# A change to a kernel

A Trainium2 kernel in raw Bass. Each change is traced through the code before it is run; then its result is given, and at the end why.

## The inputs

From the reference program:

~~~python
kernel_name = 'mk_cond_seq_d2_seqx_r4_04b5e0'
~~~

The reference program's inputs, by name, type and shape:

~~~text
x: float32 [2, 1024, 256]
cond_1024: float32 [2, 256]
mask_BxS_bk1: bool [2, 1024]
L0_cond_qkv_w: float32 [768, 256]
L0_cond_qkv_b: float32 [768]
L0_cond_proj_w: float32 [256, 256]
L0_cond_proj_b: float32 [256]
L0_cond_fc1_w: float32 [1024, 256]
L0_cond_fc1_b: float32 [1024]
L0_cond_fc2_w: float32 [256, 1024]
L0_cond_fc2_b: float32 [256]
L0_cond_ada_w: float32 [1536, 256]
L0_cond_ada_b: float32 [1536]
L1_cond_ln_g: float32 [256]
L1_cond_ln_b: float32 [256]
L1_cond_Wg: float32 [256, 256]
L1_cond_bg: float32 [256]
L1_cond_Wb: float32 [256, 256]
L1_cond_bb: float32 [256]
L1_cond_Wqkv: float32 [768, 256]
L1_cond_bqkv: float32 [768]
L1_cond_Wp: float32 [256, 256]
L1_cond_bp: float32 [256]
L1_cond_W1: float32 [1024, 256]
L1_cond_b1: float32 [1024]
L1_cond_W2: float32 [256, 1024]
L1_cond_b2: float32 [256]
~~~

## The kernel

This version passes the check below. Parts that the changes do not touch are left out, as marked.

~~~python
import math
from contextlib import ExitStack
import concourse.bass as bass
from concourse import mybir
ALU = mybir.AluOpType
ACT = mybir.ActivationFunctionType
AX = mybir.AxisListType
F32 = mybir.dt.float32
BF16 = mybir.dt.bfloat16
U8 = mybir.dt.uint8
P = 128
B, N, C = 2, 1024, 256
H, HD = 16, 16
MLP = 4 * C
TT = N // P
CC = C // P
HG = 4
GROUPS = H // HG
QW = 512
QH = N // QW
TQ = QW // P
KT = N // P
ITEMS = GROUPS * QH
FC = MLP // P
TB = 4
BW = N // TB
LAYERS = 2
UNITS = LAYERS * B
EPS = (1e-6, 1e-5)
GELU_SCALE = (2.0 / math.pi) ** 0.5
GELU_CUBE = 0.044715
MASKED = -float(2 ** 30)
PARTS_Q = (0, 0, 0, 1, 1, 2)
PARTS_K = (0, 1, 2, 0, 1, 0)
ROW_MASK = len(PARTS_Q) * HD
ROW_MAX = ROW_MASK + 1
ROWS = ROW_MAX + 3
VW = HD + 1
CW = 32
SLOTS = 3
COLS = dict(qk0=0, qk1=4, fc1=8, mod=16, lng=28, lnb=30)
NCOLS = 32
ROWV = ("v0", "v1", "proj0", "proj1", "fc2", "gate_msa", "gate_mlp", "gamma", "beta", "ln_g", "ln_b")
def schedule():
    plan = []
    def norm(u, k):
        return [[("stats", u, k, 0)], [("stats", u, k, 1)],
                *[[("xn", u, k, th)] + [("lnT", u, k, th, cc) for cc in range(CC)] for th in range(2)]]
    def before(u):
        steps = [*norm(u, 0), *[[("qk", u, j), ("qk", u, j + 1)] for j in (0, 4, 2, 6)]]
        steps[-1].append(("bias_in", u, 0))
        return steps
    def after(u):
        def half(th):
            return [[("opT", u, th, cc) for cc in range(CC)], [("proj", u, t) for t in range(4 * th, 4 * th + 4)]]
        if u >= B:
            return [*half(0), [("stats", u, 1, 0)], *half(1), [("stats", u, 1, 1)], *[[("fin", u, t)] for t in range(TT)]]
        n = norm(u, 1)
        steps = [*half(0), n[0], *half(1), *n[1:]]
        steps[-1].append(("bias_in", u, 1))
        for tb in range(TB):
            f = [[("fc1", u, tb, k)] for k in range(4)]
            g = [[("tanh", u, tb, k)] for k in range(4)]
            o = [[("gelu", u, tb, k)] for k in range(4)]
            steps += [f[0] + f[1], g[0] + g[1], o[0] + o[1] + f[2] + f[3], g[2] + g[3], o[2] + o[3],
                      [("fc2", u, tb, 0), ("fc2", u, tb, 1)]]
        return steps
    def scores_max(u, i, m):
        u, i = u + i // ITEMS, i % ITEMS
        return [("smax", u, i, m)] if u < UNITS else []
    def after_max(kind, u, i):
        u, i = u + i // ITEMS, i % ITEMS
        return [(kind, u, i)] if u < UNITS else []
    plan += [("mod",)] + [("rows", b, k) for b in range(B) for k in range(4)]
    for steps in before(0):
        plan += steps
    plan += [("load", 0, 0), ("load", 0, 1), ("load", 0, 2)]
    side = [[("v", 0, t)] for t in range(TT)] + before(1)
    for s in range(16):
        for k in range(4):
            plan += scores_max(0, s // 8, 4 * (s % 8) + k)
            if k % 2:
                plan += side.pop(0) if side else []
        if s == 7:
            plan += [("neg", 0, 0)]
        if s == 10:
            plan += [("mrow", 0, 0)]
    plan += [("neg", 0, 1)]
    for steps in side:
        plan += steps
    for u in range(UNITS):
        side = [[]] + (after(u - 1) if u > 0 else []) + (before(u + 1) if 0 < u < UNITS - 1 else [])
        for i in range(ITEMS):
            for s in range(KT):
                plan += [("st", u, i, s, 0), ("st", u, i, s, 1)]
                plan += scores_max(u, i + 2, 4 * s)
                plan += [("st", u, i, s, 2), ("st", u, i, s, 3)]
                plan += scores_max(u, i + 2, 4 * s + 1)
                if s > 0:
                    plan.append(("pv", u, i, s - 1))
                elif i > 0:
                    plan += [("pv", u, i - 1, KT - 1), ("evac", u, i - 1)]
                elif u > 0:
                    plan += [("pv", u - 1, ITEMS - 1, KT - 1), ("evac", u - 1, ITEMS - 1)]
                plan += scores_max(u, i + 2, 4 * s + 2)
                if u > 0 and i == 0 and s == 0:
                    plan.append(("v", u, KT - 1))
                if i == ITEMS - 1 and s > 0 and u + 1 < UNITS:
                    plan.append(("v", u + 1, s - 1))
                if side:
                    plan += side.pop(0)
                plan += scores_max(u, i + 2, 4 * s + 3)
                if s == 1 and u * ITEMS + i > 0:
                    plan.append(("oT", *divmod(u * ITEMS + i - 1, ITEMS)))
                if s == 2:
                    plan += after_max("mrow", u, i + 1)
                if s == 7:
                    plan += after_max("neg", u, i + 2)
                if (i, s) == (0, 1) and u > 0:
                    plan.append(("load", u, 2))
                if (i, s) == (2, 1):
                    plan.append(("load", u, 3))
                if (i, s) == (5, 3) and u + 1 < UNITS:
                    plan.append(("load", u + 1, 0))
                if (i, s) == (6, 1) and u + 1 < UNITS:
                    plan.append(("load", u + 1, 1))
        assert not side
    u = UNITS - 1
    plan += [("pv", u, ITEMS - 1, KT - 1), ("evac", u, ITEMS - 1), ("oT", u, ITEMS - 1)]
    for steps in after(u):
        plan += steps
    return plan
def taker(e):
    kind = e[0]
    if kind in ("mod", "rows", "v", "oT", "proj", "fc2"):
        return "dve"
    if kind == "qk":
        return "dve" if e[1] // B == 0 and e[2] < 4 else "act"
    if kind in ("lnT", "mrow", "opT", "fc1"):
        return "act"
    return None
def build(nc, x, cT, mask, adaT, WgT, WbT, qkvT0, qkvT1, projT0, projT1, fc1T, fc2T, cols, rows, out):
    plan = schedule()
    jobs, taken = {}, {"dve": 0, "act": 0}
    order = []
    for e in plan:
        if (w := taker(e)) is not None:
            taken[w] += 1
            jobs[e] = (len(order), w, taken[w])
            order.append(e)
    def count(kind, *before):
        n = 0
        for e in plan:
            if e[0] == kind:
                n += 1
                if e == (kind, *before):
                    return n
        raise ValueError((kind, before))
    counts = {}
# ... lines 160 to 162 left out
        counts[e] = seen[e[0]]
    scratch = nc.dram_tensor("qk_parts", (2, 2, 3, C, N), BF16, kind="Internal").ap()
    mask_rows = nc.dram_tensor("mask_rows", (3, 2, N), BF16, kind="Internal").ap()
    with ExitStack() as ctx:
        def sb(name, shape, dt=F32):
            return ctx.enter_context(nc.sbuf_tensor(name, shape, dt))
        def bank(name):
            return ctx.enter_context(nc.psum_tensor(name, [P, 512], F32))
        def sem(name):
            return ctx.enter_context(nc.semaphore(name))
# ... lines 173 to 181 left out
        qs = [sb(f"qs{i}", [P, HG, N], BF16) for i in range(SLOTS)]
        ks = [sb(f"ks{i}", [P, HG, N], BF16) for i in range(SLOTS)]
        va = sb("va", [P, KT, H, VW])
        prob = sb("prob", [P, 2, HG, QW])
        mx = sb("mx", [P, 2, HG * TQ, 2])
        negm = sb("negm", [P, 2, HG * TQ])
        mpart = sb("mpart", [P, 2, 3, HG * TQ], BF16)
        mrow = sb("mrow", [3 * HG, 2, QW], BF16)
# ... lines 190 to 192 left out
        oT = sb("oT", [P, CC, N])
# ... lines 194 to 200 left out
        col = sb("col", [P, NCOLS])
# ... lines 202 to 205 left out
        l1c = sb("l1c", [P, 4, B])
        cs = sb("cs", [P, CC, B])
        sig = sb("sig", [P, 2, CC, B])
        sc = sb("sc", [P, CC, B])
        vq = sb("vq", [P, B, N], BF16)
        idf = sb("idf", [P, P])
        idb = sb("idb", [P, P], BF16)
        wada = prob[:, :, :, :].rearrange("p a h q -> p (a h q)")[:, 0:CC * 6 * C].rearrange("p (k n) -> p k n", k=CC)
        gef = ge[:, :, :].rearrange("p f t -> p (f t)")
        wg = gef[:, 0:512].rearrange("p (k n) -> p k n", k=CC)
        wb = gef[:, 512:1024].rearrange("p (k n) -> p k n", k=CC)
        scB = gef[:, 1024:1536].rearrange("p (k b n) -> p k b n", k=CC, b=B)
        cB = gef[:, 1536:2048].rearrange("p (k b n) -> p k b n", k=CC, b=B)
        m8 = xn[:, :, :].rearrange("p t c -> p (t c)").bitcast(U8)[:, 0:B * N].rearrange("p (b n) -> p b n", b=B)
        mk8 = xn[:, :, :].rearrange("p t c -> p (t c)").bitcast(U8)[0:B, B * N:(B + 1) * N]
        mk = otok[:, :, :].rearrange("p t c -> p (t c)").bitcast(BF16)[0:3, 0:2 * N].rearrange("p (s n) -> p s n", s=2)
        A = [bank(f"A{i}") for i in range(3)]
        acc = bank("acc")
        M = [bank(f"M{i}") for i in range(2)]
        J = [bank(f"J{i}") for i in range(2)]
        s_x = [sem(f"s_x{b}") for b in range(B)]
        s_small = sem("s_small")
        s_ada = sem("s_ada")
        s_w = {n: sem(f"s_w_{n}") for n in ("qkv0", "qkv1", "proj0", "proj1", "fc1", "fc2")}
        s_id = sem("s_id")
        s_const = sem("s_const")
        s_ones = sem("s_ones")
        s_act0 = sem("s_act0")
        s_dve0 = sem("s_dve0")
        s_mask = sem("s_mask")
        s_acc = sem("s_acc")
# ... lines 237 to 246 left out
        rstd_done = sem("rstd_done")
# ... lines 248 to 253 left out
        exp_done = sem("exp_done")
        pv_done = sem("pv_done")
        acc_out = sem("acc_out")
        mx_full = sem("mx_full")
        mx_out = sem("mx_out")
        neg_done = sem("neg_done")
        mpart_done = sem("mpart_done")
# ... lines 261 to 267 left out
        block = ctx.enter_context(nc.Block())
        def slot(u, g):
            return (u * GROUPS + g) % SLOTS
        def loads(u, g):
            return (u * GROUPS + g) // SLOTS + 1
        def item(u, i):
            return u * ITEMS + i
        def wait_bank(eng, e):
            n = jobs[e][0]
            if n >= 2:
                _, w, c = jobs[order[n - 2]]
                eng.wait_ge(job_out[w], c)
            return J[n % 2]
        def job_ready(eng, e):
            eng.wait_ge(job_full, jobs[e][0] + 1)
            return J[jobs[e][0] % 2]
        def job_taken(eng, e):
            _, w, c = jobs[e]
            eng.wait_ge(job_out[w], c)
        LOADS = 2 * len(PARTS_Q) + 2
        @block.sync
        def _(sp):
            for b in range(B):
                if b == 1:
                    sp.dma_start(wada, adaT.rearrange("(k p) n -> p k n", p=P)).then_inc(s_ada, 16)
                    sp.dma_start(wg, WgT.rearrange("(k p) n -> p k n", p=P)).then_inc(s_ada, 16)
                    sp.dma_start(wb, WbT.rearrange("(k p) n -> p k n", p=P)).then_inc(s_ada, 16)
                sp.dma_start(xs[:, b * TT:(b + 1) * TT, :], x[b].rearrange("(t p) c -> p t c", p=P)).then_inc(s_x[b], 16)
            for name, dst, src, k in (("qkv0", wqkv[0], qkvT0, CC), ("proj0", wproj[0], projT0, CC), ("fc1", wfc1, fc1T, CC),
                                      ("fc2", wfc2, fc2T, FC), ("qkv1", wqkv[1], qkvT1, CC), ("proj1", wproj[1], projT1, CC)):
                sp.dma_start(dst[:, :, :], src.rearrange("(k p) n -> p k n", p=P)).then_inc(s_w[name], 16)
            def store_parts(u, j):
                n = counts[("qk", u, j)]
                sp.wait_ge(parts_done, n)
                if u >= 2 and j == 0:
                    for g in range(GROUPS):
                        sp.wait_ge(loaded[slot(u - 2, g)], 16 * LOADS * loads(u - 2, g))
                side, cc, th = j // 4, j // 2 % 2, j % 2
                dst = scratch[u % 2, side, :, cc * P:(cc + 1) * P, th * 512:(th + 1) * 512]
                sp.dma_start(dst.rearrange("r c n -> c r n"), parts[:, (n - 1) % 2, :, :]).then_inc(stored[(n - 1) % 2], 16)
            def load_group(u, g):
                s = slot(u, g)
                jn = counts[("qk", u, 5 if g < 2 else 7)]
                for k in range(2):
                    sp.wait_ge(stored[k], 16 * (jn // 2))
                n = u * GROUPS + g
                if n >= SLOTS:
                    pu, pg = divmod(n - SLOTS, GROUPS)
                    sp.wait_ge(st_full, counts[("st", pu, 2 * pg + 1, 7, 3)])
                    sp.wait_ge(mx_full, counts[("smax", pu, 2 * pg + 1, 31)])
                rows_h = slice(g * HG * HD, (g + 1) * HG * HD)
                for dst, side, which in ((qs[s], 0, PARTS_Q), (ks[s], 1, PARTS_K)):
                    for r, part in enumerate(which):
                        sp.dma_start(dst[r * HD:(r + 1) * HD, :, :],
                                     scratch[u % 2, side, part, rows_h, :].rearrange("(h d) n -> d h n", d=HD)).then_inc(loaded[s], 16)
                kind = u if u < B else 2
                for side, dst in enumerate((qs[s], ks[s])):
                    sp.dma_start(dst[ROW_MASK:ROW_MASK + 1, :, :],
                                 mask_rows[kind:kind + 1, side:side + 1, :].to_broadcast([1, HG, N])).then_inc(loaded[s], 16)
            def put_max(u, i):
                e = ("mrow", u, i)
                job_taken(sp, e)
                s, qh = slot(u, i // 2), i % 2
                k = item(u, i) % 2
                for part in range(3):
                    sp.dma_start(qs[s][ROW_MAX + part:ROW_MAX + part + 1, :, qh * QW:(qh + 1) * QW],
                                 mrow[part * HG:(part + 1) * HG, k, :]).then_inc(mrow_in[k], 16)
            sp.wait_ge(s_mask, 1)
            sp.dma_start(mask_rows, mk).then_inc(s_mrows, 16)
# ... lines 337 to 349 left out
            for k in range(4):
                sp.wait_ge(s_out[k], 16 * B * TT // 4)
        @block.tensor
        def _(pe):
            def mod():
                pe.wait_ge(s_dve0, 1)
                pe.wait_ge(s_ada, 48)
                bank_ = wait_bank(pe, ("mod",))
                chunks = [(wada, sc, m) for m in (0, 1, 2, 3, 6, 7, 8, 9)] + [(wg, cs, 0), (wg, cs, 1), (wb, cs, 0), (wb, cs, 1)]
                for n, (w, v, m) in enumerate(chunks):
                    for k in range(CC):
                        mm = pe.matmul(bank_[:, n * B:(n + 1) * B], w[:, k, m * P:(m + 1) * P], v[:, k, :],
                                       start=(k == 0), stop=(k == CC - 1))
                mm.then_inc(job_full, 1)
            def rows_(b, n):
                bank_ = wait_bank(pe, ("rows", b, n))
                w, v = ((wada[:, :, 2 * C:3 * C], scB), (wada[:, :, 5 * C:6 * C], scB), (wg, cB), (wb, cB))[n]
                for k in range(CC):
                    mm = pe.matmul(bank_[:, 0:C], v[:, k, b, :], w[:, k, :], start=(k == 0), stop=(k == CC - 1))
                mm.then_inc(job_full, 1)
            def lnT(e):
                _, u, k, th, cc = e
                bank_ = wait_bank(pe, e)
                pe.wait_ge(xn_done, 4 * counts[("xn", u, k, th)])
                for t in range(4):
                    mm = pe.transpose(bank_[:, t * P:(t + 1) * P], xn[:, t, cc * P:(cc + 1) * P], idf[:, :])
                mm.then_inc(job_full, 1)
            def qk(e):
                _, u, j = e
                side, cc, th = j // 4, j // 2 % 2, j % 2
                bank_ = wait_bank(pe, e)
                pe.wait_ge(s_w[f"qkv{u // B}"], 16)
                job_taken(pe, ("lnT", u, 0, th, CC - 1))
                for k in range(CC):
                    mm = pe.matmul(bank_[:, :], wqkv[u // B][:, k, side * C + cc * P:side * C + (cc + 1) * P],
                                   hT[:, k, th * 512:(th + 1) * 512], start=(k == 0), stop=(k == CC - 1))
                mm.then_inc(job_full, 1)
            def v(e):
                _, u, t = e
                bank_ = wait_bank(pe, e)
                for k in range(CC):
                    mm = pe.matmul(bank_[:, 0:C], hT[:, k, t * P:(t + 1) * P], wqkv[u // B][:, k, 2 * C:3 * C],
                                   start=(k == 0), stop=(k == CC - 1))
                mm.then_inc(job_full, 1)
            def smax(e):
                _, u, i, m = e
                n = counts[e]
                h, qt, kh = m // 8, m // 2 % 4, m % 2
                s, q0 = slot(u, i // 2), (i % 2) * QW + qt * P
                if m == 0:
                    pe.wait_ge(loaded[s], 16 * LOADS * loads(u, i // 2))
                if n > 2:
                    pe.wait_ge(mx_out, n - 2)
                pe.matmul(M[(n - 1) % 2][:, :], qs[s][0:ROW_MAX, h, q0:q0 + P], ks[s][0:ROW_MAX, h, kh * 512:(kh + 1) * 512],
                          start=True, stop=True).then_inc(mx_full, 1)
            def mrow_(e):
                bank_ = wait_bank(pe, e)
                k = item(e[1], e[2]) % 2
                pe.wait_ge(mpart_done, item(e[1], e[2]) + 1)
                for t in range(TQ):
                    mm = pe.matmul(bank_[0:3 * HG, t * P:(t + 1) * P],
                                   mpart[:, k, :, :].rearrange("p r (h t) -> p (r h) t", t=TQ)[:, :, t], idb[:, :],
                                   start=True, stop=True)
                mm.then_inc(job_full, 1)
            def st(e):
                _, u, i, s, h = e
                n = counts[e]
                sl, q0 = slot(u, i // 2), (i % 2) * QW
                if s == 0 and h == 0:
                    k = item(u, i)
                    pe.wait_ge(mrow_in[k % 2], 48 * (k // 2 + 1))
                if n > 3:
                    pe.wait_ge(exp_done, n - 3)
                pe.matmul(A[(n - 1) % 3][:, :], ks[sl][0:ROWS, h, s * P:(s + 1) * P], qs[sl][0:ROWS, h, q0:q0 + QW],
                          start=True, stop=True).then_inc(st_full, 1)
            def pv(e):
                _, u, i, s = e
                n = counts[e]
                pe.wait_ge(exp_done, HG * n)
                if i == 0:
                    job_taken(pe, ("v", u, s))
                if s == 0:
                    if item(u, i) > 0:
                        pe.wait_ge(acc_out, item(u, i))
                    else:
                        pe.wait_ge(s_acc, 1)
                for h in range(HG):
                    mm = pe.matmul(acc[h * CW:h * CW + VW, :], va[:, s, (i // 2) * HG + h, :], prob[:, (n - 1) % 2, h, :],
                                   start=(s == 0), stop=(s == KT - 1), skip_group_check=True)
                mm.then_inc(pv_done, 1)
            def oT_(e):
                bank_ = wait_bank(pe, e)
                n = item(e[1], e[2])
                pe.wait_ge(acc_out, n + 1)
                for t in range(TQ):
                    mm = pe.transpose(bank_[:, t * P:(t + 1) * P], oraw[:, n % 2, t * P:(t + 1) * P], idf[:, :])
                mm.then_inc(job_full, 1)
            def opT(e):
                _, u, th, cc = e
                bank_ = wait_bank(pe, e)
                job_taken(pe, ("oT", u, ITEMS - 2 + th))
                for t in range(4):
                    mm = pe.transpose(bank_[:, t * P:(t + 1) * P], otok[:, 4 * th + t, cc * P:(cc + 1) * P], idf[:, :])
                mm.then_inc(job_full, 1)
            def proj(e):
                _, u, t = e
                bank_ = wait_bank(pe, e)
                pe.wait_ge(s_w[f"proj{u // B}"], 16)
                job_taken(pe, ("opT", u, t // 4, CC - 1))
                for k in range(CC):
                    mm = pe.matmul(bank_[:, 0:C], oT[:, k, t * P:(t + 1) * P], wproj[u // B][:, k, :],
                                   start=(k == 0), stop=(k == CC - 1))
                mm.then_inc(job_full, 1)
            def fc1(e):
                _, u, tb, f2 = e
                bank_ = wait_bank(pe, e)
                pe.wait_ge(s_w["fc1"], 16)
                job_taken(pe, ("lnT", u, 1, tb // 2, CC - 1))
                for f in range(2):
                    for k in range(CC):
                        c0 = (2 * f2 + f) * P
                        mm = pe.matmul(bank_[:, f * BW:(f + 1) * BW], wfc1[:, k, c0:c0 + P], hT[:, k, tb * BW:(tb + 1) * BW],
                                       start=(k == 0), stop=(k == CC - 1))
                mm.then_inc(job_full, 1)
            def fc2(e):
                _, u, tb, t = e
                bank_ = wait_bank(pe, e)
                pe.wait_ge(s_w["fc2"], 16)
                pe.wait_ge(gelu_done, counts[("gelu", u, tb, FC // 2 - 1)])
                for f in range(FC):
                    mm = pe.matmul(bank_[:, 0:C], ge[:, f, t * P:(t + 1) * P], wfc2[:, f, :], start=(f == 0), stop=(f == FC - 1))
                mm.then_inc(job_full, 1)
            pe.wait_ge(s_id, 2)
            does = dict(lnT=lnT, qk=qk, v=v, smax=smax, mrow=mrow_, st=st, pv=pv, oT=oT_, opT=opT, proj=proj, fc1=fc1, fc2=fc2)
            for e in plan:
                if e[0] == "mod":
                    mod()
                elif e[0] == "rows":
                    rows_(e[1], e[2])
                elif e[0] in does:
                    does[e[0]](e)
        @block.scalar
        def _(act):
            act.dma_start(cs[:, :, :], cT.rearrange("(k p) b -> p k b", p=P)).then_inc(s_small, 16)
            act.dma_start(col[:, :], cols).then_inc(s_small, 16)
            act.dma_start(row[:, :, :], rows.rearrange("(o r) c -> o r c", o=1).to_broadcast([P, len(ROWV), C])).then_inc(s_small, 16)
            act.dma_start(mk8, mask).then_inc(s_small, 16)
            act.dma_start(m8, mask.rearrange("(o b) n -> o b n", o=1).to_broadcast([P, B, N])).then_inc(s_small, 16)
            act.wait_ge(s_small, 80)
            act.activation(sig[:, 0, :, :], cs[:, :, :], ACT.Exp, scale=-1.0).then_inc(s_act0, 1)
            def lnT(e):
                _, u, k, th, cc = e
                if u == 0 and k == 0:
                    act.wait_ge(s_modc, 1)
                if u < B:
                    a, b_ = modc[:, 4 * k + 2 + cc, u % B:u % B + 1], modc[:, 4 * k + cc, u % B:u % B + 1]
                else:
                    a, b_ = l1c[:, cc, u % B:u % B + 1], l1c[:, 2 + cc, u % B:u % B + 1]
                bank_ = job_ready(act, e)
                act.activation(hT[:, cc, th * 512:(th + 1) * 512], bank_[:, :], ACT.Identity, bias=b_, scale=a).then_inc(job_act, 1)
            def qk(e):
                _, u, j = e
                n = counts[e]
                side, cc = j // 4, j // 2 % 2
                c0 = COLS[f"qk{u // B}"] + 2 * side + cc
                bank_ = job_ready(act, e)
                if n > 2:
                    act.wait_ge(parts_done, n - 2)
                act.activation(qf[:, (n - 1) % 2, :], bank_[:, :], ACT.Identity, bias=col[:, c0:c0 + 1]).then_inc(job_act, 1)
            def mrow_(e):
                k = item(e[1], e[2])
                bank_ = job_ready(act, e)
                if k >= 2:
                    act.wait_ge(mrow_in[k % 2], 48 * (k // 2))
                act.activation(mrow[:, k % 2, :], bank_[0:3 * HG, :], ACT.Identity).then_inc(job_act, 1)
            def st(e):
                _, u, i, s, h = e
                n = counts[e]
                step = (n - 1) // HG
                act.wait_ge(st_full, n)
                if step >= 2:
                    act.wait_ge(pv_done, step - 1)
                act.activation(prob[:, step % 2, h, :], A[(n - 1) % 3][:, :], ACT.Exp).then_inc(exp_done, 1)
            def evac(e):
                n = item(e[1], e[2])
                act.wait_ge(pv_done, KT * (n + 1))
                if n >= 2:
                    job_taken(act, ("oT", *divmod(n - 2, ITEMS)))
                act.activation(oraw[:, n % 2, :], acc[:, :], ACT.Identity).then_inc(acc_out, 1)
            def opT(e):
                _, u, th, cc = e
                bank_ = job_ready(act, e)
                act.activation(oT[:, cc, th * 512:(th + 1) * 512], bank_[:, :], ACT.Identity).then_inc(job_act, 1)
            def fc1(e):
                _, u, tb, f2 = e
                bank_ = job_ready(act, e)
                if u == 0 and tb == 0 and f2 == 0:
                    act.wait_ge(s_rows, 1)
                if tb > 0:
                    act.wait_ge(job_full, jobs[("fc2", u, tb - 1, 1)][0] + 1)
                n = counts[e]
                if n > 2:
# ... lines 552 to 557 left out
            def tanh(e):
                n = counts[e]
                g = gi[:, (n - 1) % 2, :, :]
                act.wait_ge(cube_done, n)
                act.activation(g, g, ACT.Tanh, scale=GELU_SCALE).then_inc(tanh_done, 1)
            does = dict(lnT=lnT, mrow=mrow_, st=st, evac=evac, opT=opT, fc1=fc1, tanh=tanh)
            for e in plan:
                if e[0] in does:
                    does[e[0]](e)
                elif e[0] == "qk" and taker(e) == "act":
                    qk(e)
        @block.vector
        def _(dve):
            own = [0]
            def link(ins):
                own[0] += 1
                ins.then_inc(dve_self, 1)
                dve.wait_ge(dve_self, own[0])
            R = {n: row[:, k, :] for k, n in enumerate(ROWV)}
            dve.wait_ge(s_act0, 1)
            link(dve.tensor_scalar(sig[:, 1, :, :], sig[:, 0, :, :], 1.0, None, ALU.add))
            link(dve.reciprocal(sig[:, 0, :, :], sig[:, 1, :, :]))
            link(dve.tensor_tensor(sc[:, :, :], cs[:, :, :], sig[:, 0, :, :], ALU.mult))
            dve.tensor_copy(scB, sc[:, :, :].rearrange("p k (b o) -> p k b o", o=1).to_broadcast([P, CC, B, P]))
            dve.tensor_copy(cB, cs[:, :, :].rearrange("p k (b o) -> p k b o", o=1).to_broadcast([P, CC, B, P])).then_inc(s_dve0, 1)
            dve.memset(acc[:, :], 0.0).then_inc(s_acc, 1)
            link(dve.memset(mk[:, 0, :], 1.0))
            link(dve.memset(mk[:, 1, :], 0.0))
            dve.tensor_copy(mk[0:B, 0, :], mk8)
            dve.tensor_scalar(mk[0:B, 1, :], mk8, -1.0, -MASKED, ALU.add, ALU.mult).then_inc(s_mask, 1)
            link(dve.tensor_scalar(vq[:, :, :], m8, float(HD) ** -0.5, None, ALU.mult))
            def mod():
                bank_ = job_ready(dve, ("mod",))
                bias = col[:, COLS["mod"]:COLS["mod"] + 12].rearrange("p (n o) -> p n o", o=1).to_broadcast([P, 12, B])
                own[0] += 0
                dve.tensor_tensor(modc[:, :, :], bank_[:, 0:12 * B].rearrange("p (n b) -> p n b", b=B), bias, ALU.add).then_inc(job_dve, 1)
                dve.wait_ge(job_dve, jobs[("mod",)][2])
                link(dve.tensor_scalar(modc[:, 2:4, :], modc[:, 2:4, :], 1.0, None, ALU.add))
                link(dve.tensor_scalar(modc[:, 6:8, :], modc[:, 6:8, :], 1.0, None, ALU.add))
                for cc in range(CC):
                    g, b_ = (col[:, COLS[n] + cc:COLS[n] + cc + 1] for n in ("lng", "lnb"))
                    dve.tensor_scalar(l1c[:, cc, :], modc[:, 8 + cc, :], g, None, ALU.mult)
                    link(dve.tensor_scalar(l1c[:, 2 + cc, :], modc[:, 8 + cc, :], b_, None, ALU.mult))
                dve.tensor_tensor(l1c[:, 2:4, :], l1c[:, 2:4, :], modc[:, 10:12, :], ALU.add).then_inc(s_modc, 1)
            def rows_(b, n):
# ... lines 603 to 605 left out
                dve.tensor_tensor(gate[:, b, n, :], bank_[:, 0:C], R[name], ALU.add).then_inc(job_dve, 1)
                dve.wait_ge(job_dve, jobs[e][2])
                if n < 2:
                    link(dve.tensor_tensor(gbias[:, b, n, :], gate[:, b, n, :], R[("proj0", "fc2")[n]], ALU.mult))
                if n == 1:
                    link(dve.tensor_scalar(gate[:, b, n, :], gate[:, b, n, :], 0.5, None, ALU.mult))
                if n == 3:
# ... lines 613 to 616 left out
                    if b == B - 1:
                        dve.memset(rec[:, :, :, :], 0.0).then_inc(s_rows, 1)
            def stats(e):
                _, u, k, th = e
                b = u % B
                if k == 0 and u < B:
                    dve.wait_ge(s_x[b], 16)
                for t in range(4 * th, 4 * th + 4):
                    i = dve.bn_stats(stat[:, t, :], xs[:, b * TT + t, :])
                link(i)
                for t in range(4 * th, 4 * th + 4):
                    i = dve.bn_aggr(mv[:, t, :], stat[:, t, :])
                i.then_inc(stats_done, 1)
                dve.wait_ge(stats_done, counts[e])
            def xn_(e):
                _, u, k, th = e
                dve.wait_ge(rstd_done, counts[("stats", u, k, th)])
                n = counts[e]
                if n > 1:
                    prev = [p for p in plan[:plan.index(e)] if p[0] == "lnT"][-1]
                    dve.wait_ge(job_full, jobs[prev][0] + 1)
                if th == 0 and (before := sum(p[0] == "fin" for p in plan[:plan.index(e)])):
                    for k4 in range(4):
                        dve.wait_ge(s_out[k4], 16 * before // 4)
                for t in range(4):
                    tt = 4 * th + t
                    dve.tensor_scalar(xn[:, t, :], xs[:, (u % B) * TT + tt, :], mv[:, tt, 0:1], rstd[:, 1, tt:tt + 1],
                                      ALU.subtract, ALU.mult).then_inc(xn_done, 1)
            def qk(e):
                _, u, j = e
                n = counts[e]
                cc, th = j // 2 % 2, j % 2
                c0 = COLS["qk0"] + cc
                bank_ = job_ready(dve, e)
                if n > 2:
                    dve.wait_ge(parts_done, n - 2)
                dve.scalar_tensor_tensor(out=qf[:, (n - 1) % 2, :], in0=bank_[:, :], scalar=col[:, c0:c0 + 1],
                                         in1=vq[:, u, th * 512:(th + 1) * 512], op0=ALU.add, op1=ALU.mult).then_inc(job_dve, 1)
            def v(e):
                _, u, t = e
                bank_ = job_ready(dve, e)
                if u > 0:
                    dve.wait_ge(pv_done, counts[("pv", u - 1, ITEMS - 1, t)])
                dve.tensor_tensor(va[:, t, :, 0:HD], bank_[:, 0:C].rearrange("p (h d) -> p h d", h=H),
                                  R[f"v{u // B}"].rearrange("p (h d) -> p h d", h=H), ALU.add).then_inc(job_dve, 1)
            def smax(e):
                _, u, i, m = e
                n = counts[e]
                dve.wait_ge(mx_full, n)
                dve.tensor_reduce(mx[:, item(u, i) % 2, m // 2, m % 2:m % 2 + 1], M[(n - 1) % 2][:, :], AX.X, ALU.max).then_inc(mx_out, 1)
            def neg(e):
                k = item(e[1], e[2])
                dve.wait_ge(mx_out, counts[("smax", e[1], e[2], 31)])
                if k >= 2:
                    dve.wait_ge(mpart_done, k - 1)
                dve.tensor_reduce(negm[:, k % 2, :], mx[:, k % 2, :, :], AX.X, ALU.max, negate=True).then_inc(neg_done, 1)
                dve.wait_ge(neg_done, k + 1)
            def oT_(e):
                _, u, i = e
                k = item(u, i)
                bank_ = job_ready(dve, e)
                o = bank_[:, :].rearrange("p (t h w) -> p t h w", t=TQ, w=CW)
# ... lines 679 to 682 left out
                g, qh = i // 2, i % 2
                if i < 2 and u > 0:
                    dve.wait_ge(job_full, jobs[("opT", u - 1, i, CC - 1)][0] + 1)
                dst = otok[:, qh * TQ:(qh + 1) * TQ, g * HG * HD:(g + 1) * HG * HD].rearrange("p t (h d) -> p t h d", h=HG)
                dve.tensor_tensor(dst, o[:, :, :, 0:HD], r.rearrange("p t (h o) -> p t h o", o=1).to_broadcast([P, TQ, HG, HD]),
                                  ALU.mult).then_inc(job_dve, 1)
            def residual(e, t, k):
# ... lines 690 to 694 left out
                if u < B:
                    link(dve.tensor_tensor(tmp[:, t % 2, :], bank_[:, 0:C], gate[:, u % B, k, :], ALU.mult))
                    dve.tensor_tensor(xt, tmp[:, t % 2, :], xt, ALU.add).then_inc(job_dve, 1)
                else:
                    dve.tensor_tensor(xt, bank_[:, 0:C], xt, ALU.add).then_inc(job_dve, 1)
                if t % 4 == 3:
                    dve.wait_ge(job_dve, jobs[e][2])
            def gelu(e):
                _, u, tb, f2 = e
                n = counts[e]
                dve.wait_ge(tanh_done, n)
                y = ge[:, 2 * f2:2 * f2 + 2, :]
                dve.scalar_tensor_tensor(out=y, in0=gi[:, (n - 1) % 2, :, :], scalar=1.0, in1=y, op0=ALU.add,
                                         op1=ALU.mult).then_inc(gelu_done, 1)
            def fin(e):
                _, u, t = e
                b = u % B
                k = t % 4
                n = counts[e]
                if t == 0:
                    dve.wait_ge(rstd_done, counts[("stats", u, 1, 1)])
                if n > 4:
                    dve.wait_ge(s_out[k], 16 * ((n - 1) // 4))
                    dve.wait_ge(fin_x, n - 4)
                link(dve.tensor_scalar(xn[:, k, :], xs[:, b * TT + t, :], mv[:, t, 0:1], rstd[:, 1, t:t + 1], ALU.subtract, ALU.mult))
                link(dve.tensor_tensor(xn[:, k, :], xn[:, k, :], gate[:, b, 2, :], ALU.mult))
                link(dve.tensor_tensor(xn[:, k, :], xn[:, k, :], gate[:, b, 3, :], ALU.add))
                dve.tensor_tensor(xn[:, k, :], xn[:, k, :], xs[:, b * TT + t, :], ALU.add).then_inc(fin_x, 1)
            does = dict(stats=stats, xn=xn_, v=v, smax=smax, neg=neg, oT=oT_, fin=fin, gelu=gelu)
            for e in plan:
                if e[0] == "mod":
                    mod()
                elif e[0] == "rows":
                    rows_(e[1], e[2])
                elif e[0] == "proj":
                    residual(e, e[2], 0)
                elif e[0] == "fc2":
                    residual(e, 2 * e[2] + e[3], 1)
                elif e[0] == "qk" and taker(e) == "dve":
                    qk(e)
                elif e[0] in does:
                    does[e[0]](e)
        @block.gpsimd
        def _(pool):
            own = [0]
            def link(ins):
                own[0] += 1
                ins.then_inc(pool_self, 1)
                pool.wait_ge(pool_self, own[0])
# ... lines 744 to 749 left out
            for s in range(SLOTS):
                pool.memset(ks[s][ROW_MASK:ROWS, :, :], 1.0).then_inc(s_ones, 1)
                pool.wait_ge(s_ones, s + 1)
            pool.memset(power[:, :], -0.5).then_inc(s_const, 1)
            link(pool.memset(va[:, :, :, HD:VW], 1.0))
            def stats(e):
                _, u, k, th = e
                ts = slice(4 * th, 4 * th + 4)
                pool.wait_ge(stats_done, counts[e])
                pool.wait_ge(s_const, 1)
                readers = [p for p in plan[:plan.index(e)] if p[0] == "fin" or p[0] == "xn" and p[3] == th]
                if readers and readers[-1][0] == "xn":
                    pool.wait_ge(xn_done, 4 * counts[readers[-1]])
                elif readers:
                    pool.wait_ge(fin_x, counts[readers[-1]])
                link(pool.tensor_scalar(rstd[:, 0, ts], mv[:, ts, 1], EPS[u // B], 1.0, ALU.add, ALU.mult))
                pool.tensor_tensor(rstd[:, 1, ts], rstd[:, 0, ts], power[:, ts], ALU.pow).then_inc(rstd_done, 1)
            def qk(e):
                n = counts[e]
                k = (n - 1) % 2
                job_taken(pool, e)
                if n > 2:
                    pool.wait_ge(stored[k], 16 * ((n - 1) // 2))
                f = qf[:, k, :]
                link(pool.tensor_scalar(parts[:, k, 0, :], f, 1.0, 0.0, ALU.mult, ALU.add))
                link(pool.tensor_tensor(f, f, parts[:, k, 0, :], ALU.subtract))
                link(pool.tensor_scalar(parts[:, k, 1, :], f, 1.0, 0.0, ALU.mult, ALU.add))
                pool.tensor_tensor(parts[:, k, 2, :], f, parts[:, k, 1, :], ALU.subtract).then_inc(parts_done, 1)
            def neg(e):
                n = item(e[1], e[2])
                k = n % 2
                pool.wait_ge(neg_done, n + 1)
                if n >= 2:
                    pool.wait_ge(job_full, jobs[("mrow", *divmod(n - 2, ITEMS))][0] + 1)
                f = negm[:, k, :]
                link(pool.tensor_scalar(mpart[:, k, 0, :], f, 1.0, 0.0, ALU.mult, ALU.add))
                link(pool.tensor_tensor(f, f, mpart[:, k, 0, :], ALU.subtract))
                link(pool.tensor_scalar(mpart[:, k, 1, :], f, 1.0, 0.0, ALU.mult, ALU.add))
                pool.tensor_tensor(mpart[:, k, 2, :], f, mpart[:, k, 1, :], ALU.subtract).then_inc(mpart_done, 1)
            def bias_in(e):
                _, u, k = e
                pool.wait_ge(xn_done, 4 * counts[("xn", u, k, 1)])
                if u == 0 and k == 0:
                    pool.wait_ge(s_rows, 1)
                bias = gbias[:, u % B, k, :] if u < B else row[:, ROWV.index("proj1"), :]
                for t in range(TT):
                    xt = xs[:, (u % B) * TT + t, :]
                    i = pool.tensor_tensor(xt, xt, bias, ALU.add)
                i.then_inc(biased, 1)
            def fc1(e):
                _, u, tb, f2 = e
                n = counts[e]
                g = gi[:, (n - 1) % 2, :, :]
                job_taken(pool, e)
                link(pool.tensor_scalar(g, g, GELU_CUBE, 1.0, ALU.mult, ALU.add))
                pool.tensor_tensor(g, g, ge[:, 2 * f2:2 * f2 + 2, :], ALU.mult).then_inc(cube_done, 1)
# ... lines 806 to 809 left out
def kernel(**inputs):
# ... lines 811 to 814 left out
    def t(w):
        return np.ascontiguousarray(w.T)
    def chunks(v):
        return v.reshape(-1, P).T
# ... lines 819 to 821 left out
    cols = np.concatenate([
        chunks(b0[:2 * C]), chunks(b1[:2 * C]), chunks(a["L0_cond_fc1_b"]),
        chunks(ada[0]), chunks(ada[1]), chunks(ada[3]), chunks(ada[4]), chunks(a["L1_cond_bg"]), chunks(a["L1_cond_bb"]),
        chunks(a["L1_cond_ln_g"]), chunks(a["L1_cond_ln_b"])], axis=1)
    rows = np.stack([b0[2 * C:], b1[2 * C:], a["L0_cond_proj_b"], a["L1_cond_bp"], a["L0_cond_fc2_b"], ada[2], ada[5],
                     a["L1_cond_bg"], a["L1_cond_bb"], a["L1_cond_ln_g"], a["L1_cond_ln_b"]])
# ... lines 828 to 835 left out
    args = [nc.dram_tensor(n, v.shape, mybir.dt.from_np(v.dtype), kind="ExternalInput").ap() for n, v in arrays.items()]
    args.append(nc.dram_tensor("out_0", (B, N, C), F32, kind="ExternalOutput").ap())
# ... lines 838 to 841 left out
~~~

## The check

Each version is built for the chip and then run in the instruction-level simulator with its race detector on. The run must end, and the outputs must be finite and agree with the reference within bounds. A version can fail by a data race, a semaphore race, a deadlock, NaN or inf, wrong values, a read of memory that it has not written, or a refusal by the build. The simulator fills memory that was never written with NaN and refuses most reads of bytes that still belong to an earlier tile.

## Change 1, to the kernel above

~~~diff
--- before.py
+++ after.py
@@ -1,3 +1,4 @@
+import itertools
 import math
 from contextlib import ExitStack
 import concourse.bass as bass
@@ -21,6 +22,7 @@
 TQ = QW // P
 KT = N // P
 ITEMS = GROUPS * QH
+STEPS = ITEMS * KT
 FC = MLP // P
 TB = 4
 BW = N // TB
@@ -35,6 +37,8 @@
 ROW_MASK = len(PARTS_Q) * HD
 ROW_MAX = ROW_MASK + 1
 ROWS = ROW_MAX + 3
+NA, NM, NJ = 2, 3, 2
+LEAD = 12
 VW = HD + 1
 CW = 32
 SLOTS = 3
@@ -54,7 +58,7 @@
         def half(th):
             return [[("opT", u, th, cc) for cc in range(CC)], [("proj", u, t) for t in range(4 * th, 4 * th + 4)]]
         if u >= B:
-            return [*half(0), [("stats", u, 1, 0)], *half(1), [("stats", u, 1, 1)], *[[("fin", u, t)] for t in range(TT)]]
+            return [x for th in range(2) for x in (*half(th), [("stats", u, 1, th)] + [("fin", u, t) for t in range(4 * th, 4 * th + 4)])]
         n = norm(u, 1)
         steps = [*half(0), n[0], *half(1), *n[1:]]
         steps[-1].append(("bias_in", u, 1))
@@ -65,69 +69,70 @@
             steps += [f[0] + f[1], g[0] + g[1], o[0] + o[1] + f[2] + f[3], g[2] + g[3], o[2] + o[3],
                       [("fc2", u, tb, 0), ("fc2", u, tb, 1)]]
         return steps
-    def scores_max(u, i, m):
-        u, i = u + i // ITEMS, i % ITEMS
-        return [("smax", u, i, m)] if u < UNITS else []
-    def after_max(kind, u, i):
-        u, i = u + i // ITEMS, i % ITEMS
-        return [(kind, u, i)] if u < UNITS else []
-    plan += [("mod",)] + [("rows", b, k) for b in range(B) for k in range(4)]
-    for steps in before(0):
+    def maxima(step, k):
+        u, i, m = step // STEPS, step // KT % ITEMS, 4 * (step % KT) + k
+        if u >= UNITS:
+            return []
+        return [("smax", u, i, m)] + ([("neg", u, i)] if m == 4 * KT - 1 else [])
+    def max_rows(step):
+        u, i = step // STEPS, step // KT % ITEMS
+        return [("mrow", u, i)] if step % KT == KT - 1 and 0 <= u < UNITS else []
+    plan += [("mod",)]
+    first = before(0)
+    for steps in first[:6]:
         plan += steps
-    plan += [("load", 0, 0), ("load", 0, 1), ("load", 0, 2)]
-    side = [[("v", 0, t)] for t in range(TT)] + before(1)
-    for s in range(16):
+    plan.append(("load", 0, 0))
+    side = first[6:] + [[("load", 0, 1)]] + [[("rows", b, k) for k in range(4)] for b in range(B)]
+    side += [[("v", 0, t), ("v", 0, t + 1)] for t in range(0, TT, 2)] + [[("load", 0, 2)]]
+    side = side[:5] + [x for pair in itertools.zip_longest(side[5:], before(1), fillvalue=[]) for x in pair]
+    for step in range(LEAD):
         for k in range(4):
-            plan += scores_max(0, s // 8, 4 * (s % 8) + k)
+            plan += maxima(step, k)
             if k % 2:
                 plan += side.pop(0) if side else []
-        if s == 7:
-            plan += [("neg", 0, 0)]
-        if s == 10:
-            plan += [("mrow", 0, 0)]
-    plan += [("neg", 0, 1)]
+        plan += max_rows(step - 2)
     for steps in side:
         plan += steps
     for u in range(UNITS):
-        side = [[]] + (after(u - 1) if u > 0 else []) + (before(u + 1) if 0 < u < UNITS - 1 else [])
+        last = u == UNITS - 1
+        side = [[], []] + (after(u - 1) if u > 0 else []) + (before(u + 1) if 0 < u < UNITS - 1 else [])
+        if last:
+            end = after(u)
+            side += [[]] * (7 * KT + 2 - len(side)) + end[:3]
         for i in range(ITEMS):
             for s in range(KT):
-                plan += [("st", u, i, s, 0), ("st", u, i, s, 1)]
-                plan += scores_max(u, i + 2, 4 * s)
-                plan += [("st", u, i, s, 2), ("st", u, i, s, 3)]
-                plan += scores_max(u, i + 2, 4 * s + 1)
-                if s > 0:
-                    plan.append(("pv", u, i, s - 1))
-                elif i > 0:
-                    plan += [("pv", u, i - 1, KT - 1), ("evac", u, i - 1)]
-                elif u > 0:
-                    plan += [("pv", u - 1, ITEMS - 1, KT - 1), ("evac", u - 1, ITEMS - 1)]
-                plan += scores_max(u, i + 2, 4 * s + 2)
-                if u > 0 and i == 0 and s == 0:
-                    plan.append(("v", u, KT - 1))
-                if i == ITEMS - 1 and s > 0 and u + 1 < UNITS:
-                    plan.append(("v", u + 1, s - 1))
-                if side:
-                    plan += side.pop(0)
-                plan += scores_max(u, i + 2, 4 * s + 3)
+                step = u * STEPS + i * KT + s + LEAD
+                extra = list(side.pop(0)) if side else []
+                if i == ITEMS - 1 and s > 0 and not last:
+                    extra.append(("v", u + 1, s - 1))
+                if i == 0 and s == 0 and u > 0:
+                    extra.append(("v", u, KT - 1))
                 if s == 1 and u * ITEMS + i > 0:
-                    plan.append(("oT", *divmod(u * ITEMS + i - 1, ITEMS)))
-                if s == 2:
-                    plan += after_max("mrow", u, i + 1)
-                if s == 7:
-                    plan += after_max("neg", u, i + 2)
+                    extra.append(("oT", *divmod(u * ITEMS + i - 1, ITEMS)))
+                extra += max_rows(step - 2)
+                for k in range(4):
+                    plan += [("st", u, i, s, k)] + maxima(step, k)
+                    if len(extra) > 2:
+                        plan += extra[:len(extra) // 4]
+                        extra = extra[len(extra) // 4:]
+                if u + i + s > 0:
+                    n = u * STEPS + i * KT + s - 1
+                    pu, pi, ps = n // STEPS, n // KT % ITEMS, n % KT
+                    plan.append(("pv", pu, pi, ps))
+                    if ps == KT - 1:
+                        plan.append(("evac", pu, pi))
+                plan += extra
                 if (i, s) == (0, 1) and u > 0:
                     plan.append(("load", u, 2))
                 if (i, s) == (2, 1):
                     plan.append(("load", u, 3))
-                if (i, s) == (5, 3) and u + 1 < UNITS:
+                if (i, s) == (4, 7 if u else 1) and not last:
                     plan.append(("load", u + 1, 0))
-                if (i, s) == (6, 1) and u + 1 < UNITS:
+                if (i, s) == (6, 1) and not last:
                     plan.append(("load", u + 1, 1))
-        assert not side
-    u = UNITS - 1
+        assert not side, len(side)
     plan += [("pv", u, ITEMS - 1, KT - 1), ("evac", u, ITEMS - 1), ("oT", u, ITEMS - 1)]
-    for steps in after(u):
+    for steps in end[3:]:
         plan += steps
     return plan
 def taker(e):
@@ -219,11 +224,12 @@
         m8 = xn[:, :, :].rearrange("p t c -> p (t c)").bitcast(U8)[:, 0:B * N].rearrange("p (b n) -> p b n", b=B)
         mk8 = xn[:, :, :].rearrange("p t c -> p (t c)").bitcast(U8)[0:B, B * N:(B + 1) * N]
         mk = otok[:, :, :].rearrange("p t c -> p (t c)").bitcast(BF16)[0:3, 0:2 * N].rearrange("p (s n) -> p s n", s=2)
-        A = [bank(f"A{i}") for i in range(3)]
+        A = [bank(f"A{i}") for i in range(NA)]
         acc = bank("acc")
-        M = [bank(f"M{i}") for i in range(2)]
-        J = [bank(f"J{i}") for i in range(2)]
+        M = [bank(f"M{i}") for i in range(NM)]
+        J = [bank(f"J{i}") for i in range(NJ)]
         s_x = [sem(f"s_x{b}") for b in range(B)]
+        s_cond = sem("s_cond")
         s_small = sem("s_small")
         s_ada = sem("s_ada")
         s_w = {n: sem(f"s_w_{n}") for n in ("qkv0", "qkv1", "proj0", "proj1", "fc1", "fc2")}
@@ -274,13 +280,13 @@
             return u * ITEMS + i
         def wait_bank(eng, e):
             n = jobs[e][0]
-            if n >= 2:
-                _, w, c = jobs[order[n - 2]]
+            if n >= NJ:
+                _, w, c = jobs[order[n - NJ]]
                 eng.wait_ge(job_out[w], c)
-            return J[n % 2]
+            return J[n % NJ]
         def job_ready(eng, e):
             eng.wait_ge(job_full, jobs[e][0] + 1)
-            return J[jobs[e][0] % 2]
+            return J[jobs[e][0] % NJ]
         def job_taken(eng, e):
             _, w, c = jobs[e]
             eng.wait_ge(job_out[w], c)
@@ -288,7 +294,7 @@
         @block.sync
         def _(sp):
             for b in range(B):
-                if b == 1:
+                if b == 0:
                     sp.dma_start(wada, adaT.rearrange("(k p) n -> p k n", p=P)).then_inc(s_ada, 16)
                     sp.dma_start(wg, WgT.rearrange("(k p) n -> p k n", p=P)).then_inc(s_ada, 16)
                     sp.dma_start(wb, WbT.rearrange("(k p) n -> p k n", p=P)).then_inc(s_ada, 16)
@@ -398,9 +404,9 @@
                 s, q0 = slot(u, i // 2), (i % 2) * QW + qt * P
                 if m == 0:
                     pe.wait_ge(loaded[s], 16 * LOADS * loads(u, i // 2))
-                if n > 2:
-                    pe.wait_ge(mx_out, n - 2)
-                pe.matmul(M[(n - 1) % 2][:, :], qs[s][0:ROW_MAX, h, q0:q0 + P], ks[s][0:ROW_MAX, h, kh * 512:(kh + 1) * 512],
+                if n > NM:
+                    pe.wait_ge(mx_out, n - NM)
+                pe.matmul(M[(n - 1) % NM][:, :], qs[s][0:ROW_MAX, h, q0:q0 + P], ks[s][0:ROW_MAX, h, kh * 512:(kh + 1) * 512],
                           start=True, stop=True).then_inc(mx_full, 1)
             def mrow_(e):
                 bank_ = wait_bank(pe, e)
@@ -418,9 +424,9 @@
                 if s == 0 and h == 0:
                     k = item(u, i)
                     pe.wait_ge(mrow_in[k % 2], 48 * (k // 2 + 1))
-                if n > 3:
-                    pe.wait_ge(exp_done, n - 3)
-                pe.matmul(A[(n - 1) % 3][:, :], ks[sl][0:ROWS, h, s * P:(s + 1) * P], qs[sl][0:ROWS, h, q0:q0 + QW],
+                if n > NA:
+                    pe.wait_ge(exp_done, n - NA)
+                pe.matmul(A[(n - 1) % NA][:, :], ks[sl][0:ROWS, h, s * P:(s + 1) * P], qs[sl][0:ROWS, h, q0:q0 + QW],
                           start=True, stop=True).then_inc(st_full, 1)
             def pv(e):
                 _, u, i, s = e
@@ -490,12 +496,12 @@
                     does[e[0]](e)
         @block.scalar
         def _(act):
-            act.dma_start(cs[:, :, :], cT.rearrange("(k p) b -> p k b", p=P)).then_inc(s_small, 16)
-            act.dma_start(col[:, :], cols).then_inc(s_small, 16)
+            act.dma_start(cs[:, :, :], cT.rearrange("(k p) b -> p k b", p=P)).then_inc(s_cond, 16)
+            act.dma_start(col[:, :], cols).then_inc(s_cond, 16)
             act.dma_start(row[:, :, :], rows.rearrange("(o r) c -> o r c", o=1).to_broadcast([P, len(ROWV), C])).then_inc(s_small, 16)
             act.dma_start(mk8, mask).then_inc(s_small, 16)
             act.dma_start(m8, mask.rearrange("(o b) n -> o b n", o=1).to_broadcast([P, B, N])).then_inc(s_small, 16)
-            act.wait_ge(s_small, 80)
+            act.wait_ge(s_cond, 32)
             act.activation(sig[:, 0, :, :], cs[:, :, :], ACT.Exp, scale=-1.0).then_inc(s_act0, 1)
             def lnT(e):
                 _, u, k, th, cc = e
@@ -529,7 +535,7 @@
                 act.wait_ge(st_full, n)
                 if step >= 2:
                     act.wait_ge(pv_done, step - 1)
-                act.activation(prob[:, step % 2, h, :], A[(n - 1) % 3][:, :], ACT.Exp).then_inc(exp_done, 1)
+                act.activation(prob[:, step % 2, h, :], A[(n - 1) % NA][:, :], ACT.Exp).then_inc(exp_done, 1)
             def evac(e):
                 n = item(e[1], e[2])
                 act.wait_ge(pv_done, KT * (n + 1))
@@ -580,6 +586,7 @@
             link(dve.tensor_tensor(sc[:, :, :], cs[:, :, :], sig[:, 0, :, :], ALU.mult))
             dve.tensor_copy(scB, sc[:, :, :].rearrange("p k (b o) -> p k b o", o=1).to_broadcast([P, CC, B, P]))
             dve.tensor_copy(cB, cs[:, :, :].rearrange("p k (b o) -> p k b o", o=1).to_broadcast([P, CC, B, P])).then_inc(s_dve0, 1)
+            dve.wait_ge(s_small, 48)
             dve.memset(acc[:, :], 0.0).then_inc(s_acc, 1)
             link(dve.memset(mk[:, 0, :], 1.0))
             link(dve.memset(mk[:, 1, :], 0.0))
@@ -663,7 +670,7 @@
                 _, u, i, m = e
                 n = counts[e]
                 dve.wait_ge(mx_full, n)
-                dve.tensor_reduce(mx[:, item(u, i) % 2, m // 2, m % 2:m % 2 + 1], M[(n - 1) % 2][:, :], AX.X, ALU.max).then_inc(mx_out, 1)
+                dve.tensor_reduce(mx[:, item(u, i) % 2, m // 2, m % 2:m % 2 + 1], M[(n - 1) % NM][:, :], AX.X, ALU.max).then_inc(mx_out, 1)
             def neg(e):
                 k = item(e[1], e[2])
                 dve.wait_ge(mx_out, counts[("smax", e[1], e[2], 31)])
@@ -711,8 +718,8 @@
                 b = u % B
                 k = t % 4
                 n = counts[e]
-                if t == 0:
-                    dve.wait_ge(rstd_done, counts[("stats", u, 1, 1)])
+                if t % 4 == 0:
+                    dve.wait_ge(rstd_done, counts[("stats", u, 1, t // 4)])
                 if n > 4:
                     dve.wait_ge(s_out[k], 16 * ((n - 1) // 4))
                     dve.wait_ge(fin_x, n - 4)
~~~

### Trace

1. Hunks in order.
 - Header: `itertools`, `STEPS` = 64, `NA, NM, NJ = 2, 3, 2`, `LEAD = 12`.
 - `after(u >= B)`: `fin` 0..3 moves between the halves.
 - Plan body: `maxima`, `max_rows`, a new prologue, and `rows`, `v`, `load`, `neg`, `mrow`, `pv`, `oT` moved.
 - Banks: A 3 to 2, M 2 to 3, J 2.
 - New `s_cond`; `wait_bank`/`job_ready` use `NJ`.
 - SP issues ada weights before x[0].
 - PE, ACT and DVE index M and A by `NM`, `NA`.
 - `s_small` is split: ACT waits `s_cond` 32, DVE waits `s_small` 48.
 - `fin` waits per half.

2. PSUM. 2 + 1 + 3 + 2 = 8 banks, one per 2 KiB. `smax` n=4 writes M[0] after `mx_out` 1, and DVE reads M[(n-1)%3] for n=1 in M[0]. `st` n=3 writes A[0] after `exp_done` 1; ACT reads A[(n-1)%2]. The last `smax`, n=1024, writes M[0] after `mx_out` 1021, the reader of M[0]. The moduli agree on all sides.

3. Does A with two banks stall? `st` for step g, k=2 needs the exp of (g,0), which waits `pv_done` g-1. That count comes from the pv of step g-2, issued in step g-1 after its `st` calls. It is earlier in PE order, so nothing circular.

4. Start-up semaphores. cs and col increment `s_cond` to 32, and ACT waits the full value; `s_act0` carries it to DVE, `s_dve0` to PE. row, mk8 and m8 increment `s_small` to 48; `dve.wait_ge(s_small, 48)` precedes the reads of mk8, m8 and `R`. Pool reads `row` only in `bias_in` for u >= 2, after `xn_done` from DVE behind that wait. Both waits demand the full sum, so no partial DMA count satisfies them. m8 and mk8 lie in xn: `xn_` comes after their reads on DVE, with the linked `vq` in between.

5. Prologue. `before(0)` has 8 steps; `first[:6]` ends with qk 4,5. Qk counts go 0,1,4,5,2,3,6,7, so `load(0,0)` waits `stored` 32 with exactly two stores issued per buffer. `load(0,1)` waits the same 32 with more stores issued; but pool `qk` waits `stored[k]` for the previous store before refilling `parts`, so a third store implies the second landed. `load(0,2)` waits 64 after all eight, before qk(1,0). LEAD pops 24 slots against 5 + 16 = 21 entries.

6. Is hT lost to unit 1 before `v(0,t)`? The zip gives v01, stats, v23, stats, v45, xn/lnT th=0, v67, xn/lnT th=1. lnT th=0 overwrites tokens 0..511 (t 0..3) after v 0..3; th=1 follows v 4..7. ACT waits `job_full`, and the Trainium skill on TensorE states matmuls complete in program order. Closed.

7. `rows` now follow first[6:], whose `bias_in(0,0)` makes Pool wait `s_rows`. DVE and PE must reach rows(1,3) without Pool getting past `bias_in`: qk 6,7 are handled by Pool before `bias_in`, smax needs PE, DVE and `load(0,0)`, whose stores wait for Pool's qk 0,1,4,5, also before `bias_in`, `neg(0,0)` comes at step 7, rows(1) at step 2. No cycle. wada aliases prob: the first Exp waits `st_full`, behind all `rows` matmuls on PE.

8. Maxima. Item j has neg at step 8j+7, main step 8j-5, i.e. (j-1, s=3); mrow at s=5; `st` at (j,0). Item 0: mrow at lead step 9. Item 1: main (0,5), used at (1,0). Item 31: neg at main step 243, mrow 245. Negative steps give u=-1 and an empty list. mx parity reuse follows neg in DVE order with its `neg_done` wait.

9. Loads. smax(u+1,0,0) is at main 52 = (6,4); `load(u+1,0)` at (4,1) or (4,7). For u=1, side is 2 + 32 + 8 = 42 long; qk 4,5 of unit 2 are at index 39 = (4,7), appended before the load. Its slot's prior group has items 2,3, ended at (3,7). `load(u+1,1)` at (6,1): prior items 4,5 ended. `load(u,2)` at (0,1): prior items 6,7 of u-1. `load(u,3)` at (2,1): prior items 0,1; its smax starts at (4,4). All consistent.

10. `v(u+1,s-1)` waits on DVE for pv(u,7,s-1), and extras longer than 2 are emitted before that pv. At i=7 side is empty for u<3: extra is v, plus oT at s=1 or mrow at s=5, at most 2, so it follows pv. v(u,7) at (0,0) also follows pv(u-1,7,7). No deadlock.

11. opT(u-1,0) sits at index 2, after oT(u-1,7) at (0,1); opT th=1 is at index 5, before oT(u,1) at (2,1). For u=3, 58 entries pad to (7,2), where opT(3,0) needs oT(3,6), emitted at (7,1). oT(3,7) precedes end[3:].

12. Split `fin`. stats(u,1,0) follows proj 0..3, whose t=3 waits `job_dve`. fin 0 waits the first half's `rstd_done`, fin 4 the second's. Pool for stats(2,1,1) finds fin(2,3) last, and `fin_x` 4 comes after xn(3,0,1) on DVE; bias_in(3,0) already waited that `xn_done`. stats(3,1,0) waits fin(2,7). proj 4..7 write other xs tiles than fin 0..3 read. xn slots: n > 4 waits `s_out`; the first four follow the PE transposes of unit 3 through the later proj jobs. end[2] is spread over k in order.

13. residual, fc1, oT_, rows_ and kernel are partly left out; the diff leaves those lines alone and nothing is assumed of them.

14. Forecast: no fault followed from any step. The riskiest new access is the ACT write of hT for unit 1 amid `v(0,t)`, closed by `side[5:]` being zipped with `before(1)` and the `job_full` wait. The expectation is a pass, with the unseen waits as the remaining doubt.

Verdict before the run: it passes the check (chance of passing: 86 in 100).

### Result

The version passed the check.

## Why change 1 passed

A near version read memory that it had not written, or went out of bounds:

~~~text
RuntimeError: Attempt to read data for sbuf tensor mpart (id: 25) accessed memory that's uninitialized
~~~

From that version to this one:

~~~diff
--- before.py
+++ after.py
@@ -77,5 +77,5 @@
     def max_rows(step):
         u, i = step // STEPS, step // KT % ITEMS
-        return [("mrow", u, i)] if step % KT == KT - 1 and u < UNITS else []
+        return [("mrow", u, i)] if step % KT == KT - 1 and 0 <= u < UNITS else []
     plan += [("mod",)]
     first = before(0)
~~~

The passing version holds because its new prologue calls `max_rows(step - 2)` from step 0, so the first two arguments are -2 and -1, and the helper returns nothing for either. For -2, `step % KT` is 6. For -1 it is 7, which equals `KT - 1`, so the first test is met. Floor division gives u = -1, and `step // KT % ITEMS` gives i = 7. Only `0 <= u < UNITS` rejects that entry.

The near version tested only `u < UNITS`, which -1 satisfies, so at prologue step 1 it planned `("mrow", -1, 7)`. There `item(-1, 7)` is -1 and `k` is 1. The guard `pe.wait_ge(mpart_done, item(e[1], e[2]) + 1)` becomes a wait for 0, which is already met. The matmul then reads `mpart[:, 1]`, which Pool's `neg` first writes only for item 1. The message names the tensor `mpart`, uninitialized. It does not name the instruction, so the `mrow_` matmul is the likely reader.

The deciding rule comes from the code (Python floor division and modulo on a negative step, and a wait for 0) and the stated simulator rule on unwritten memory.

With the lower bound, item 0 gets `neg` at prologue step 7 and `mrow` at step 9, behind a wait for 1.

The trace in hindsight. The forecast was right. Step 8 decided it: "Negative steps give u=-1 and an empty list" is exactly the line the near version lacked, though the step did not work out that -1 passes the `step % KT` test or that the wait would be for 0.

Step 10 is false in "extras longer than 2 are emitted before that pv": three entries give `3 // 4 = 0`, so none goes out early, and four send out one, leaving three for after `pv`. Its conclusion stands, since at i = 7 for u < 3 there are at most two. The same arithmetic limits step 12's "end[2] is spread over k in order": of its five entries two go out between the `st` calls, and the other three follow `pv`, still in order.

Step 13 left the unprinted lines open. The simulator pass shows no failure from them in this run; their behaviour on a chip is not run.

To carry over. When a planning helper is called with a lagged step such as `step - 2`, evaluate it at the first negative values: Python's floor division and modulo can yield a valid-looking index, and a semaphore wait derived from it can fall to 0.
